# A change to a kernel

A Trainium2 kernel in raw Bass. Each change is traced through the code before it is run; then its result is given, and at the end why.

## The inputs

From the reference program:

~~~python
kernel_name = 'mk_flamingo_gated_d1_seqx_r4_4389c5'
~~~

The reference program's inputs, by name, type and shape:

~~~text
x: float32 [8, 256, 256]
ctx_1024: float32 [8, 256, 256]
mask_BxS2_bf1: bool [8, 256]
mask_BxSxS2_bf1: bool [8, 256, 256]
g_xattn: float32 [1]
g_ffn: float32 [1]
L0_xattn_Wq: float32 [256, 256]
L0_xattn_Wk: float32 [256, 256]
L0_xattn_Wv: float32 [256, 256]
L0_xattn_Wo: float32 [256, 256]
L0_xattn_bo: float32 [256]
L0_ffn_clip_x: float32 [1]
L0_ffn_clip_down: float32 [1]
L0_ffn_w_gate: float32 [704, 256]
L0_ffn_w_up: float32 [704, 256]
L0_ffn_w_down: float32 [256, 704]
~~~

## The kernel

This version passes the check below. Parts that the changes do not touch are left out, as marked.

~~~python
from contextlib import ExitStack
import concourse.bass as bass
from concourse import mybir
P = 128
ALU = mybir.AluOpType
ACT = mybir.ActivationFunctionType
AX = mybir.AxisListType
F32 = mybir.dt.float32
BF16 = mybir.dt.bfloat16
U8 = mybir.dt.uint8
I8 = mybir.dt.int8
MAGIC = 12582912.0
QMAX = 127.0
MASKED = 1e30
EPS = 1e-5
class Chain:
    def __init__(self, engine, sem):
        self.engine, self.sem, self.base, self.n = engine, sem, 0, 0
# ... lines 19 to 24 left out
    def step(self, instruction):
        self.then(instruction)
        self.wait()
    def loop(self, i, per_iteration):
        self.before = self.base + self.n
# ... lines 30 to 34 left out
def flamingo_block(nc, x, ctx_in, mask_rows, mask_full, g_xattn, g_ffn, Wq, Wk, Wv, Wo, bo,
                   clip_x, clip_down, w_gate, w_up, w_down, out):
    B, S, E = x.shape
    I = w_gate.shape[0]
    H = 16
    D = E // H
    EC = E // P
    QC = S // P
    NT = B * QC
    T = B * S
    IC = -(-I // P)
    ILAST = I - (IC - 1) * P
    GROUPS = H // 4
    TERM_GROUPS = ((0, 3, 0), (3, 2, 1), (5, 1, 2))
    HI, MID, LO = (0, 2), (1, 1), (2, 0)
    KR = 6 * D
    KM = KR + 2
    HH = H // 2
    NB = S // 32
    NCH = 4
    CW = T // NCH
# ... lines 56 to 68 stand in the diff
                  for places in (PE_AT, PE_LAST))
    RING += [None] * (-len(RING) % 3)
    POOL_CHUNKS, DVE_CHUNKS = (1, 4), (0, 2, 3, 5)
    SCALE = float(D) ** -0.5
    assert E == 2 * P and S == 2 * P and D == 16 and CW == 512
# ... lines 74 to 77 left out
    with ExitStack() as stack:
        def sb(name, shape, dt=F32):
            return stack.enter_context(nc.sbuf_tensor(name, shape, dt))
        def pb(name, shape, dt=F32):
            return stack.enter_context(nc.psum_tensor(name, shape, dt))
        def sem(name):
            return stack.enter_context(nc.semaphore(name))
        x_rows = sb("x_rows", [P, NT, E])
        w_t = sb("w_t", [P, 4, EC, E])
        v_all = sb("v_all", [P, NT, E])
        v_cur = sb("v_cur", [P, 2, QC, H, 2 * D])
# ... lines 89 to 97 left out
        ident_f = sb("ident_f", [P, P])
        ident_b = sb("ident_b", [P, P], BF16)
        ones_f = sb("ones_f", [P, P])
        tg_bo = sb("tg_bo", [P, E])
        wd_scale = sb("wd_scale", [P, E])
        wd_diag = sb("wd_diag", [P, EC, P])
        neg_max = sb("neg_max", [P, 2, QC, H])
        max_f = sb("max_f", [HH, 2, S])
        max_parts = sb("max_parts", [HH, 2, 2, S], BF16)
        rec = sb("rec", [P, 2, NB])
        stats1 = sb("stats1", [P, 2, QC, 6])
        mv1 = sb("mv1", [P, 2, QC, 2])
# ... lines 110 to 120 stand in the diff
        mask_all = sb("mask_all", [P, 1])
        full_rows = sb("full_rows", [P, 1], mybir.dt.int32)
        pad_u8 = sb("pad_u8", [NT, P], U8)
# ... lines 124 to 129 left out
        w_scale = sb("w_scale", [P, 2 * IC + EC])
        w_inv = sb("w_inv", [P, 2 * IC + EC])
        w_scale_x = sb("w_scale_x", [P, 2 * IC])
        h_max = sb("h_max", [P, NCH * IC])
        big = sb("big", [P, IC * T])
        words = 2 * H * S // 2
        q_st = big[:, 0:words].bitcast(BF16).rearrange("p (a h s) -> p a h s", a=2, h=H)
        k_st = big[:, words:2 * words].bitcast(BF16).rearrange("p (a h s) -> p a h s", a=2, h=H)
        ctx_rows = big[:, 2 * words:2 * words + 2 * QC * E].rearrange("p (a c e) -> p a c e", a=2, c=QC)
        qk_st = big[:, 0:2 * words].bitcast(BF16).rearrange("p (w a h s) -> p w a h s", w=2, a=2, h=H)
# ... lines 140 to 153 left out
        turned = part(2 * S, True).rearrange("p (g j r) -> p g j r", g=2, j=NB)
        att = part(S).rearrange("p (j g d) -> p j g d", j=NB, g=2)
        att_t = part(2 * EC * S).rearrange("p (a c s) -> p a c s", a=2, c=EC)
# ... lines 157 to 162 stand in the diff
        up_scaled = part(CW)
        h_int = wgu_rows[:].rearrange("p g c e -> p (g c e)").bitcast(I8).rearrange(
            "p (b c t) -> p b c t", b=B, c=IC)
# ... lines 166 to 168 left out
        bank_a = pb("bank_a", [P, 3, 512])
        bank_b = pb("bank_b", [P, 4, 512])
        bank_o = pb("bank_o", [P, 512])
        bank_m = bank_a[:, 2]
        spare = (bank_o, bank_m)
# ... lines 174 to 181 left out
        idents, consts, ones_rows = sem("idents"), sem("consts"), sem("ones_rows")
# ... lines 183 to 187 left out
        stats_done, rstd_done, xn_ready = sem("stats_done"), sem("rstd_done"), sem("xn_ready")
# ... lines 189 to 196 left out
        diag_ready, diag_done, wd_scale_ready = sem("diag_ready"), sem("diag_done"), sem("wd_scale_ready")
# ... lines 198 to 201 left out
        pv_done, turn_done = sem("pv_done"), sem("turn_done")
# ... lines 203 to 205 left out
        out_scaled_done = sem("out_scaled_done")
        means_done, hat_done = sem("means_done"), sem("hat_done")
        row_done = sem("row_done")
# ... lines 209 to 215 stand in the diff
        h_int_ready, hq_ready = sem("h_int_ready"), sem("hq_ready")
        down_done, y_scaled, x2_stored = sem("down_done"), sem("y_scaled"), sem("x2_stored")
        out_last, summed, row_sum, stored_act = sem("out_last"), sem("summed"), sem("row_sum"), sem("stored_act")
        dve_chain, pool_chain = sem("dve_chain"), sem("pool_chain")
        G, CLIP, TG, EXPC, SIG = (scal[:, n:n + 2] for n in (0, 2, 4, 6, 8))
        AMAX, S_X, INV_X, HMAX, S_H, INV_H, OUT_S, PSUM_, PALL, TMP, TMP2 = (scal[:, n:n + 1] for n in range(10, 21))
        block = stack.enter_context(nc.Block())
        def tiles(b):
            return slice(QC * b, QC * b + QC) if isinstance(b, int) else bass.ds(b * QC, QC)
        def tile(t):
            return slice(t, t + 1) if isinstance(t, int) else bass.ds(t, 1)
# ... lines 227 to 230 left out
        def ring_bank(b, what):
            return bank_a[:, ring_of(b).index(what) % 3]
        def ring_free(b, what, known):
            ring = ring_of(b)
            i = ring.index(what)
            while True:
                i -= 3
                if i < 0:
                    ring, b, known = RING, b - 1, known - 1
                    i += len(ring)
                if known < 0:
                    return (mf_done, 1) if i % 3 == 2 else None
                before = ring[i]
                if before == "max_tr":
# ... lines 245 to 251 left out
        def at_head(places, h, b, p, known=B, ahead=True):
# ... lines 253 to 270 left out
        def alone(engine):
            engine.sem_inc(carrier, 1)
# ... lines 273 to 277 left out
        def _(sp):
# ... lines 279 to 311 left out
            def max_rows(b, p, half):
                sp.wait_ge(mp_done, 2 * b + half + 1)
                for k in range(2):
                    sp.dma_start(q_st[KR + k:KR + k + 1, p, HH * half:HH * half + HH],
                                 max_parts[:, half, k]).then_inc(max_in[half], 16)
            for b in range(B):
# ... lines 318 to 330 left out
                if 2 <= b <= 5:
                    first, half = divmod(b - 2, 2)
# ... lines 333 to 335 left out
            def step(b, p, i=None, ahead=True, after=True):
                max_rows(b, p, 1)
                if isinstance(b, int) and b < 2:
                    sp.wait_ge(parts_out[p], 16 + 16 * B // 2)
                for quarter in range(4):
                    if quarter == 2 and ahead:
                        max_rows(b + 1, 1 - p, 0)
                    if after:
                        sp.wait_ge(s_done, H * b + 4 * quarter + 4)
                        stack_load(b + 2, p, quarter)
# ... lines 346 to 349 left out
            step(7, 1, ahead=False, after=False)
            sp.wait_ge(scale_ready, 1)
# ... lines 352 to 363 left out
        def _(pool):
            chain = Chain(pool, pool_chain)
            pool.memset(ident_f[:], 0.0).then_inc(idents, 1)
            pool.memset(ident_b[:], 0.0).then_inc(idents, 1)
            pool.wait_ge(idents, 2)
# ... lines 369 to 392 stand in the diff
            def lo_parts(b, p):
                for w in range(2):
                    pool.wait_ge(mid_done, 2 * b + w + 1)
                    pool.tensor_tensor(parts[:, p, w, LO[w]], resid[:, p, w], parts[:, p, w, MID[w]],
                                       ALU.subtract).then_inc(lo_done, 1)
# ... lines 398 to 404 stand in the diff
                chain.loop(i, 10)
                project(i * 2, 0)
# ... lines 407 to 410 left out
            for f in range(EC):
                for k in range(EC):
                    cols = slice(k * P, (k + 1) * P)
                    done = pool.tensor_copy(w_rows[:, 0, f, cols].rearrange("p (n g d) -> p n g d", n=4, g=2),
                                            w_rows[:, 3, f, cols].rearrange("p (g n d) -> p n g d", g=2, n=4))
            done.then_inc(wo_ordered, 1)
            def v_copy(b, p):
                alone(pool)
                pool.tensor_copy(v_cur[:, p, :, :, 0:D],
                                 v_all[:, tiles(b)].rearrange("p c (h d) -> p c h d", h=H)).then_inc(v_ready, 1)
            def max_split(b, half):
                pool.wait_ge(mf_done, 2 * b + half + 1)
                alone(pool)
                chain.step(pool.tensor_copy(max_parts[:, half, 0], max_f[:, half]))
                pool.tensor_tensor(max_parts[:, half, 1], max_f[:, half], max_parts[:, half, 0],
                                   ALU.subtract).then_inc(mp_done, 1)
            def second_rstd(b, p):
                pool.wait_ge(means_done, b + 1)
                alone(pool)
                rstd(newton[:, 2], mv2_now[:, p, :, 1], newton[:, 0], newton[:, 1], rs2[:, tiles(b)]).then_inc(rs2_ready, 1)
            def hat(b, p):
                pool.wait_ge(v_ready, b + 1)
                chain.step(pool.tensor_scalar(minus_mean[:, p], mv2_now[:, p, :, 0], -1.0, 0.0, ALU.mult, ALU.add))
                pool.wait_ge(rs2_ready, b + 2)
# ... lines 435 to 438 left out
                done.then_inc(hat_done, 1)
            def residual(b, c):
                pool.wait_ge(x_res_ready, b + 1)
                pool.wait_ge(out_scaled_done, QC * b + c + 1)
# ... lines 443 to 445 left out
            def scale_heads(b, pair):
# ... lines 447 to 449 left out
                pool.tensor_tensor(att[:].rearrange("p j g d -> p g j d"), turned[:, :, :, 0:D],
                                   rec[:].unsqueeze(3).to_broadcast([P, 2, NB, D]), ALU.mult).then_inc(scaled_done, 1)
            def add_bias(b):
                pool.tensor_tensor(x_rows[:, tiles(b)], x_rows[:, tiles(b)],
                                   tg_bo[:].unsqueeze(1).to_broadcast([P, QC, E]), ALU.add
                                   ).then_inc(x_res_ready, 1)
            def step(b, p):
                if b:
                    pool.wait_ge(max_in[1], 32 * b)
                max_split(b, 1)
                if b >= 3:
                    hat(b - 3, 1 - p)
                if b:
                    scale_heads(b - 1, 1)
                    pool.wait_ge(pv_done, GROUPS * b)
                v_copy(b + 1, 1 - p)
                if b >= 2:
                    residual(b - 2, 1)
                add_bias(b)
                pool.wait_ge(max_in[0], 32 * (b + 1))
                max_split(b + 1, 0)
                if b:
                    residual(b - 1, 0)
                scale_heads(b, 0)
                if 2 <= b < B - 2:
                    second_rstd(b - 2, p)
# ... lines 476 to 484 left out
            pool.wait_ge(v_stored, B + 1)
            for b in range(B - 1):
# ... lines 487 to 505 stand in the diff
            pool.wait_ge(pad_zero, 2)
            def over_scale(n):
                pool.tensor_scalar(x_int[:, n].rearrange("p t e -> p (t e)"), hats(n), INV_X, 0.0, ALU.mult, ALU.add
                                   ).then_inc(pool_x, 1)
            def quantise(n):
                over_scale(n)
                pool.wait_ge(pool_x, n)
                pool.tensor_copy(xq_b[:, n], x_int[:, n]).then_inc(xq_ready, 1)
            pool.wait_ge(scale_ready, 1)
            quantise(1)
            for n in range(NCH):
                for m, c in enumerate(POOL_CHUNKS):
                    pool.wait_ge(silu_done, n * IC + c + 4)
                    pool.wait_ge(up_copied, 2 * n + m + 2)
                    pool.tensor_tensor(h_all[:, c, n * CW:(n + 1) * CW], up_scaled[:], silu[:, 1], ALU.mult
# ... lines 521 to 525 left out
                    elif n < 2:
                        pool.wait_ge(pool_x, n + 2)
                        pool.tensor_copy(xq_b[:, n + 2], x_int[:, n + 2]).then_inc(xq_ready, 1)
            pool.wait_ge(x2_stored, 16 * ONTO)
            for b in range(ONTO):
                pool.wait_ge(y_scaled, b + 5)
                pool.dma_start(out_dram[:, tiles(b)], v_all[:, tiles(b)], accum_op=ALU.add).then_inc(summed, 16)
# ... lines 533 to 537 left out
        def _(act):
# ... lines 539 to 553 left out
            def xt_copy(b, p):
                act.wait_ge(xt_done, b + 1)
                act.activation(xn_t[:, p], bank_b[:, p], ACT.Copy).then_inc(xn_t_ready, 1)
            def project(b, p, j, ahead=True, pieces=(0, 0, 0), middle=None, first=None):
                for w, done in enumerate((q_done, k_done)):
# ... lines 559 to 561 left out
                    act.activation(parts[:, p, w, HI[w]], bank_a[:, w], ACT.Copy).then_inc(hi_done, 1)
# ... lines 563 to 568 left out
                for w in range(2):
                    act.wait_ge(res_done, 2 * b + w + 3)
                    act.activation(parts[:, p, w, MID[w]], resid[:, p, w], ACT.Copy).then_inc(mid_done, 1)
                    if w == 0:
                        act.wait_ge(v_done, b + 1)
                        act.activation(v_all[:, tiles(b)], bank_o[:].rearrange("p (c e) -> p c e", c=QC), ACT.Copy
                                       ).then_inc(v_stored, 1)
                if ahead:
# ... lines 577 to 585 left out
            def max_copy(b, half, start=False):
                act.wait_ge(mt_done, 2 * b + half + 1)
                if not start:
                    act.wait_ge(mp_done, 2 * b + half - 1)
                src = bank_m if start and not half else ring_bank(b - 1 + half, "max_tr" if half else "next_max_tr")
                act.activation(max_f[:, half], src[0:HH, 0:S], ACT.Copy).then_inc(mf_done, 1)
# ... lines 592 to 594 left out
            def round_weights(first, last):
                if last > first:
                    act.wait_ge(w_scaled, 1)
                for rows, whole, n, r in weight_pieces[first:last]:
                    act.activation(whole, rows, ACT.Copy, scale=w_inv[0:r, n:n + 1]).then_inc(w_rounded, 1)
            def widen_weights(whole, to, rounded):
                act.wait_ge(w_rounded, rounded)
                act.activation(to, whole, ACT.Copy).then_inc(w_whole, 1)
# ... lines 603 to 619 stand in the diff
                t = bass.ds(b * (2 * QC), 2 * QC)
                act.activation(mask_bias[:, t], mask_u8[:, t], ACT.Identity, scale=MASKED, bias=minus_masked[:]
                               ).then_inc(mask_ready, 1)
# ... lines 623 to 627 left out
            act.activation(EXPC, CLIP, ACT.Exp, scale=-1.0).then_inc(tanhs, 1)
# ... lines 629 to 632 left out
            project(6, 0, 3, ahead=False, pieces=(2, 3, 5))
            project(7, 1, 3, ahead=False, pieces=(5, 6, 8), middle=lambda: max_copy(0, 0, True))
            def exp(b, h):
                act.wait_ge(s_done, H * b + h + 1)
                if b:
                    act.wait_ge(pv_done, GROUPS * (b - 1) + h // 4 + 1)
                act.activation(probabilities(h), ring_bank(b, ("exp", h)).rearrange("p (c s) -> p c s", c=QC), ACT.Exp,
                               scale=SCALE).then_inc(exp_done, 1)
            def scaled_out(b, c, bank):
# ... lines 642 to 645 left out
                act.activation(out_scaled[:, c], bank[:, 0:E], ACT.Copy, scale=gate_x[:, t:t + 1]
                               ).then_inc(out_scaled_done, 1)
            def ffn_weights(n):
                act.wait_ge(wq_tr, n + 1)
                bank = bank_b[:, n % 2].bitcast(BF16)
                if n < 9:
                    c = 2 * (n - 6)
                    w = 2 if n < 8 else 1
                    act.activation(wd_t[:, c:c + w], bank[:, 0:w * E].rearrange("p (c e) -> p c e", c=w),
                                   ACT.Copy).then_inc(wq_ready, 1)
                else:
                    act.activation(wd_t[0:ILAST, IC - 1], bank[0:ILAST, 0:E], ACT.Copy).then_inc(wq_ready, 1)
            def other(what, b, of, start=False):
                if what == "max":
                    max_copy(b, 1, start)
                elif what == "next_max":
                    max_copy(b + 1, 0)
                else:
                    scaled_out(of, min(what[1], 1), ring_bank(b, ("out", what[1])))
            def step(b, p, ahead=True):
                if b == 0:
                    act.wait_ge(parts_out[0], 16 + 16 * B // 2)
                for h in range(H):
                    exp(b, h)
                    for what, of, _ in at_head(ACT_AT if ahead else ACT_LAST, h, b, p, b, ahead):
                        other(what, b, of, b == 0)
                    weights_beside(b, h)
            for b in range(7):
                step(b, b % 2)
            step(7, 1, ahead=False)
# ... lines 676 to 681 stand in the diff
            for c in range(QC):
                t = (B - 1) * QC + c
# ... lines 684 to 696 stand in the diff
            def silus(n, copy=True):
                for c in range(IC):
                    u = n * IC + c
# ... lines 700 to 702 left out
                    act.activation(silu[0:r, c % 3], bank_b[0:r, c % 3], ACT.Silu,
                                   scale=w_scale_x[0:r, c:c + 1]).then_inc(silu_done, 1)
                    if c in POOL_CHUNKS:
                        act.wait_ge(up_done, u + 1)
                        act.activation(up_scaled[:], bank_a[:, 0], ACT.Copy, scale=w_scale_x[:, IC + c:IC + c + 1]
# ... lines 708 to 716 stand in the diff
            act.wait_ge(h_scale_ready, 1)
            act.activation(h_int[:, 0, :, P:S], h_all[:, :, P:S], ACT.Copy, scale=INV_H).then_inc(h_int_ready, 1)
            for b in range(1, B):
                act.activation(h_int[:, b], h_all[:, :, b * S:(b + 1) * S], ACT.Copy, scale=INV_H
# ... lines 721 to 725 left out
        def _(dve):
# ... lines 727 to 733 left out
            def stats(b, p, j):
                dve.wait_ge(x_in[p], j * 16 + 16)
                alone(dve)
                for c in range(QC):
                    chain.then(dve.bn_stats(stats1[:, p, c], x_rows[:, tile(b * QC + c)]))
                chain.wait()
                alone(dve)
# ... lines 741 to 746 stand in the diff
                    done = dve.tensor_scalar(xn[:, p, c], x_rows[:, tile(b * QC + c)].squeeze(1),
                                             mv1[:, p, c, 0:1], rs1[:, p, c:c + 1], ALU.subtract, ALU.mult)
# ... lines 749 to 752 left out
            def maxima(b, p, h, bank):
                dve.wait_ge(a_done, H * b + h + 1)
                dve.tensor_reduce(neg_max[:, p, :, h], bank.rearrange("p (c s) -> p c s", c=QC),
                                  axis=AX.X, op=ALU.max, negate=True).then_inc(max_done, 1)
            def residue(b, p, w):
                dve.wait_ge(hi_done, 2 * b + w + 1)
                dve.tensor_tensor(resid[:, p, w], bank_a[:, w], parts[:, p, w, HI[w]], ALU.subtract
# ... lines 760 to 769 left out
            def mask_sums(n):
                dve.wait_ge(mask_in, 16)
                t = bass.ds(n * (NT // 4), NT // 4)
                chain.then(dve.tensor_reduce(mask_sum[:, t], mask_u8[:, t], axis=AX.X, op=ALU.add))
            def weight_amax(g):
                dve.wait_ge(ffn_w_in, 80)
                chain.then(dve.tensor_reduce(w_amax[:, bass.ds(g * IC, IC - 1)], wgu_rows[:, tile(g), 0:IC - 1].squeeze(1),
                                             axis=AX.X, op=ALU.max, apply_absolute_value=True))
                chain.then(dve.tensor_reduce(w_amax[0:ILAST, bass.ds(g * IC + (IC - 1), 1)],
                                             wgu_rows[0:ILAST, tile(g), IC - 1].squeeze(1),
                                             axis=AX.X, op=ALU.max, apply_absolute_value=True))
# ... lines 781 to 786 stand in the diff
            normalise(1, 1)
            stats(2, 0, 1)
# ... lines 789 to 803 left out
            dve.tensor_reduce(mask_all[:], mask_sum[:], axis=AX.X, op=ALU.min).then_inc(all_ready, 1)
# ... lines 805 to 809 left out
            dve.tensor_scalar(tg_bo[:], tg_bo[:], TG[:, 0:1], None, ALU.mult).then_inc(tg_ready, 1)
            chain.step(dve.tensor_scalar(EXPC, EXPC, 1.0, None, ALU.add))
            chain.then(dve.reciprocal(SIG, EXPC))
            chain.step(dve.reciprocal(poison[:], poison[:]))
            chain.step(dve.tensor_scalar(poison[:], poison[:], 0.0, None, ALU.mult))
            dve.tensor_reduce(PSUM_, poison[:], axis=AX.X, op=ALU.add).then_inc(poison_sum, 1)
            dve.tensor_scalar(gate_x[:], poison[:], TG[:, 0:1], None, ALU.add).then_inc(gate_ready, 1)
            chain.step(dve.tensor_reduce(w_amax[:, 2 * IC:], wd_rows[:], axis=AX.X, op=ALU.max, apply_absolute_value=True))
            chain.step(dve.tensor_scalar(w_scale[:], w_amax[:], 1.0 / QMAX, None, ALU.mult))
            dve.reciprocal(w_inv[:], w_scale[:]).then_inc(w_scaled, 1)
# ... lines 820 to 831 left out
            def turn(b, pair, g=slice(0, 2)):
# ... lines 833 to 836 left out
                done.then_inc(turn_done, 1)
            def reciprocals(b, pair, g=slice(0, 2), turns=1, own=False):
                dve.wait_ge(turn_done, 2 * b + pair + turns)
# ... lines 840 to 856 left out
            def residual(b):
                dve.wait_ge(x_res_ready, b + 1)
                for c in range(QC):
                    t = b * QC + c
                    dve.wait_ge(wo_done, QC * b + c + 1)
                    dve.scalar_tensor_tensor(x_rows[:, t], bank_b[:, 2 + c, 0:E], gate_x[:, t:t + 1],
                                             x_rows[:, t], ALU.mult, ALU.add).then_inc(x2_done, 1)
# ... lines 864 to 867 left out
            def row_means(b, p):
                chain.wait()
                if not (isinstance(b, int) and b == 0):
                    dve.wait_ge(hat_done, b)
# ... lines 872 to 874 left out
                done.then_inc(means_done, 1)
            def row_maxima(b):
                dve.wait_ge(hat_done, b + 2)
                dve.tensor_reduce(row_max[:, tiles(b)], v_all[:, tiles(b)], axis=AX.X, op=ALU.max,
                                  apply_absolute_value=True).then_inc(row_done, 1)
            def last_row_maxima():
                dve.wait_ge(means_done, B)
# ... lines 882 to 886 left out
                dve.tensor_reduce(row_max[:, tiles(B - 1)], v_all[:, tiles(B - 1)], axis=AX.X, op=ALU.max, apply_absolute_value=True
                                  ).then_inc(row_done, 1)
# ... lines 889 to 913 left out
            def step(b, p, known=B):
                for h in range(H):
                    for what, of, q in at_head(DVE_AT, h, b, p, known):
                        other(what, of, q)
                    maxima(b + 1, 1 - p, h, bank_b[:, h % 4])
# ... lines 919 to 926 left out
            def last_step():
# ... lines 928 to 942 left out
                groups(B - 1, 1, slice(0, 1))
                row_maxima(B - 3)
                groups(B - 1, 1, slice(1, 2), 2)
# ... lines 946 to 948 left out
                statistics(B - 1)
            for b in range(B - 1):
# ... lines 951 to 977 stand in the diff
                r, u = (P if c < IC - 1 else ILAST), n * IC + c
                if c in POOL_CHUNKS:
# ... lines 980 to 982 left out
                chain.then(dve.tensor_reduce(h_max[0:r, tile(u)], h_all[0:r, c, bass.ds(n * CW, CW)], axis=AX.X, op=ALU.max,
                                             apply_absolute_value=True))
            def products(n):
                for c, maxima_of in zip(DVE_CHUNKS, ((), (0,), (2, 1), (3,))):
# ... lines 987 to 989 left out
                    dve.scalar_tensor_tensor(h_all[0:r, c, bass.ds(n * CW, CW)], up_banks[c % 3][0:r],
                                             w_scale_x[0:r, IC + c:IC + c + 1], silu[0:r, c % 3],
                                             ALU.mult, ALU.mult).then_inc(h_done, 1)
# ... lines 993 to 999 left out
            dve.tensor_reduce(TMP2, h_max[:], axis=AX.X, op=ALU.max).then_inc(amax_part, 1)
            dve.wait_ge(amax_spread, 2)
            chain.step(dve.tensor_reduce(HMAX, bank_m[:, 0:P], axis=AX.X, op=ALU.max))
            chain.step(dve.tensor_scalar(S_H, HMAX, SIG[:, 1:2], 1.0 / QMAX, ALU.mult, ALU.mult))
# ... lines 1004 to 1027 left out
            for c in range(QC):
# ... lines 1029 to 1031 left out
                dve.tensor_tensor(x_rows[:, t], x_rows[:, t], v_all[:, t], ALU.add).then_inc(out_last, 1)
        @block.tensor
        def _(pe):
            mm, tr = nc.tensor.matmul, nc.tensor.transpose
# ... lines 1036 to 1060 left out
            def max_tr(b, p, half, to, used):
                if used:
                    pe.wait_ge(*used)
                pe.wait_ge(max_done, H * b + HH * (half + 1))
# ... lines 1065 to 1067 left out
            def early_scores(h, masked):
# ... lines 1069 to 1077 left out
                for c in range(QC):
                    to = bank_b[:, h % 4, c * S:(c + 1) * S]
# ... lines 1080 to 1083 left out
            def project(b, p, j, ahead=True, between=None, first=None):
                for w, (src, ready, done) in enumerate(((xn_t, xn_t_ready, q_done), (ctx_t, ctx_t_ready, k_done))):
                    pe.wait_ge(ready, b + 1)
                    pe.wait_ge(res_done, 2 * b + w + 1)
                    for f in range(EC):
                        for k in range(EC):
                            last = mm(bank_a[:, w, f * S:(f + 1) * S], w_t[:, w, k, f * P:(f + 1) * P],
                                      src[:, p, k * S:(k + 1) * S], start=(k == 0), stop=(k == EC - 1))
                        if f == EC - 1:
                            last.then_inc(done, 1)
# ... lines 1094 to 1098 left out
                for c in range(QC):
                    for k in range(EC):
                        last = mm(bank_o[:, c * E:(c + 1) * E], ctx_t[:, p, k * S + c * P:k * S + (c + 1) * P],
                                  w_t[:, 2, k], start=(k == 0), stop=(k == EC - 1))
                    if c == QC - 1:
                        last.then_inc(v_done, 1)
# ... lines 1105 to 1137 left out
            def ffn_weights(n):
                if n == 0:
                    pe.wait_ge(w_whole, 9)
                    pe.wait_ge(max_done, B * H)
                bank = bank_b[:, n % 2].bitcast(BF16)
# ... lines 1143 to 1162 left out
            def attend(masked):
                def scores_for_max(b, p, j, h):
                    if h % 4 == 0:
                        pe.wait_ge(stack_in[p][h // 4], 48 * j + 48)
                    pe.wait_ge(max_done, H * b + h - 3)
                    for c in range(QC):
                        to = bank_b[:, h % 4, c * S:(c + 1) * S]
# ... lines 1170 to 1174 left out
                def scores_for_exp(b, p, h, known):
# ... lines 1176 to 1180 left out
                    for k in range(QC):
                        to = ring_bank(b, ("exp", h))[:, k * S:(k + 1) * S]
                        done = mm(to, k_st[0:KM, p, h, k * P:(k + 1) * P], q_st[0:KM, p, h], start=True,
                                  stop=not masked)
                        for c in range(QC if masked else 0):
                            done = mm(to[:, c * P:(c + 1) * P],
                                      mask_bias[:, tile(b * QC + c), k * P:(k + 1) * P].squeeze(1), ident_b[:],
                                      start=False, stop=(c == QC - 1))
                    done.then_inc(s_done, 1)
                def product_with_v(b, p, g, start=False):
                    if g == 0:
                        pe.wait_ge(v_ready, b + 1)
                    pe.wait_ge(exp_done, H * b + 4 * g + 4)
                    if g % 2 == 0 and not start:
                        pe.wait_ge(turn_done, 2 * b + g // 2)
                    for k in range(QC):
                        for n in range(4):
                            h = 4 * g + n
                            done = mm(bank_o[n * 2 * D:(n + 1) * 2 * D, g % 2 * S:(g % 2 + 1) * S], v_cur[:, p, k, h],
                                      probabilities(h)[:, k], start=(k == 0), stop=(k == QC - 1))
                    done.then_inc(pv_done, 1)
                def project_out(b, p, c, to, used):
# ... lines 1203 to 1205 left out
                    for f in range(EC):
                        done = mm(to[:, 0:E], att_t[:, p, f, c * P:(c + 1) * P], w_t[:, 3, f],
                                  start=(f == 0), stop=(f == EC - 1))
                    done.then_inc(wo_done, 1)
                def other(what, b, p, of, q, known):
                    if what == "max_tr":
                        max_tr(b, p, 1, ring_bank(b, what), ring_free(b, what, known))
                    elif what == "next_max_tr":
                        max_tr(b + 1, 1 - p, 0, ring_bank(b, what), ring_free(b, what, known))
# ... lines 1215 to 1222 stand in the diff
                        if h + AHEAD < H:
                            if ahead:
                                scores_for_max(b + 1, 1 - p, j + p, h + AHEAD)
                        elif after:
                            scores_for_max(b + 2, p, j + 1, h + AHEAD - H)
                        for what, of, q in at_head(PE_AT if ahead else PE_LAST, h, b, p, known, ahead):
                            other(what, b, p, of, q, known)
# ... lines 1230 to 1237 stand in the diff
                project_and_scores(7, 1, 3, HH, masked)
                pe.wait_ge(ones_rows, 1)
                pe.wait_ge(res_done, 2 * B + 2)
# ... lines 1241 to 1249 left out
                step(7, 1, 3, 7, ahead=False, after=False)
                ffn_weights(6)
                ffn_weights(7)
                pe.wait_ge(turn_done, 2 * B)
                product_with_v(7, 1, 3)
# ... lines 1255 to 1280 stand in the diff
                    for k in range(EC):
                        for t in range(CT):
# ... lines 1283 to 1302 stand in the diff
                            alone(pe)
                            for k in range(EC):
                                cols = slice(half * 2 * P, (half + 1) * 2 * P)
                                last = mm(to[:, cols], wgu_t[:, g, k, 0:P], xq_t[:, k, cols],
                                          start=(k == 0), stop=(k == EC - 1))
# ... lines 1308 to 1314 stand in the diff
                                (bank_b[0:r, c % 3], (silu_done, u + 1), gate_done),
                                (up_banks[c % 3][0:r], up_free(n, c), up_done))):
                            pe.wait_ge(*free)
                            alone(pe)
                            for k in range(EC):
                                last = mm(to, wgu_t[:, g, k, c * P:c * P + r], xq_t[:, k, bass.ds(n * CW, CW)],
                                          start=(k == 0), stop=(k == EC - 1))
                            last.then_inc(done, 1)
                        if ahead and c == 2:
# ... lines 1324 to 1328 left out
                gate_up(NCH - 1, ahead=False)
                pe.wait_ge(amax_part, 2)
                spread(bank_m[:, 0:P], TMP2).then_inc(amax_spread, 1)
                def down_tile(b, c, to):
                    pe.wait_ge(hq_ready, b + 2 if b else c + 1)
                    for f in range(IC):
                        last = mm(to, hq[:, f, bass.ds(b * S + c * P, P)], wd_t[:, f],
                                  start=(f == 0), stop=(f == IC - 1))
                    return last
                def down(b, bank):
                    pe.wait_ge(y_scaled, b + 1)
                    for c in range(QC):
                        last = down_tile(b, c, bank_b[:, bank, c * E:(c + 1) * E])
                    last.then_inc(down_done, 1)
# ... lines 1343 to 1347 left out
                down_tile(B - 1, 1, bank_a[:, 0, 0:E]).then_inc(down_done, 1)
# ... lines 1349 to 1376 left out
~~~

## The check

Each version is built for the chip and then run in the instruction-level simulator with its race detector on. The run must end, and the outputs must be finite and agree with the reference within bounds. A version can fail by a data race, a semaphore race, a deadlock, NaN or inf, wrong values, a read of memory that it has not written, or a refusal by the build. The simulator fills memory that was never written with NaN and refuses most reads of bytes that still belong to an earlier tile. The race detector takes semaphore waits and drains, with what follows from them, as order. Queue order serves between TensorE's matmuls and transposes, except in the row-tile case below; on another engine it does not order a compute instruction's write after an earlier compute instruction's read, whatever the distance. It also counts as data races, when nothing orders them, two engines on one PSUM bank and 32-partition quadrant, reads included; two matmuls from different row tiles of one tiling mode into one bank and quadrant; and two Pool instructions in which different Q7 cores both read or both write the same 16 partitions, the cores being counted from each operand's start partition. A wait on an engine's compute instruction covers its earlier compute instructions. Most reads of SBUF or PSUM bytes last written under another tensor's name are refused, padding included.

## Change 1, to the kernel above

~~~diff
--- before.py
+++ after.py
@@ -56,13 +56,13 @@
     CT = CW // P
     ONTO = 5
     AHEAD = 2
-    PE_AT = {"max_tr": 1, ("pv", 1): H + 1, ("out", 1): 2 * H + 3, "next_max_tr": 9, ("pv", 0): 9,
-             ("out", 0): H + 11}
+    PE_AT = {"max_tr": 1, ("pv", 3): H + 2, ("out", 1): 2 * H + 4, ("pv", 0): 6, "next_max_tr": 9, ("pv", 1): 10,
+             ("out", 0): H + 12, ("pv", 2): 14}
     DVE_AT = {("row_max", 0): 3 * H + 12, ("turn", 1): H + 4, ("rec", 1): H + 5, ("back", 1): H + 9,
               ("stats", 0): 2 * H + 12, ("stats", 1): 2 * H + 12, ("turn", 0): 12,
               ("rec", 0): 13, ("means", 0): 2 * H + 13, ("back", 0): H + 3}
-    ACT_AT = {"max": 1, ("scaled", 1): 2 * H + 3, "next_max": 9, ("scaled", 0): H + 11}
-    PE_LAST = {"max_tr": 1, ("pv", 1): H + 1, ("out", 1): 2 * H + 2, ("out", 0): H + 7, ("out", 2): H + 8, ("pv", 0): 10}
+    ACT_AT = {"max": 1, ("scaled", 1): 2 * H + 4, "next_max": 9, ("scaled", 0): H + 12}
+    PE_LAST = {"max_tr": 1, ("pv", 3): H + 1, ("out", 1): 2 * H + 2, ("out", 0): H + 7, ("out", 2): H + 8, ("pv", 0): 9, ("pv", 1): 10, ("pv", 2): H - 2}
     ACT_LAST = {"max": 1, ("scaled", 1): 2 * H + 2, ("scaled", 0): H + 7, ("scaled", 2): H + 8}
     RING, LAST = ([slot for h in range(H) for slot in (("exp", h), *(what for what, at in places.items() if at % H == h
                                                                    and what[0] != "pv"))]
@@ -110,11 +110,12 @@
         rs1 = sb("rs1", [P, 2, QC])
         newton = sb("newton", [P, 3, QC])
         minus_mean = sb("minus_mean", [P, 2, QC])
-        minus_half = sb("minus_half", [P, 2, QC])
-        newton_two = sb("newton_two", [P, 3, 2, QC])
+        minus_half = sb("minus_half", [P, QC])
         stats2 = sb("stats2", [P, QC, 6])
         mv2_now = sb("mv2_now", [P, 2, QC, 2])
         rs2 = sb("rs2", [P, NT])
+        rough = sb("rough", [P, 4, QC])
+        hat_t = sb("hat_t", [P, EC, CW])
         row_max = sb("row_max", [P, NT])
         scal = sb("scal", [P, 24])
         mask_sum = sb("mask_sum", [P, NT])
@@ -157,6 +158,7 @@
         out_scaled = part(QC * E).rearrange("p (c e) -> p c e", c=QC)
         p_second = part(HH * QC * S).rearrange("p (h c s) -> p h c s", h=HH, c=QC)
         x_int = part(NCH * CT * E // 4, True).bitcast(I8).rearrange("p (a t e) -> p a t e", a=NCH, t=CT)
+        first_int = x_int[:, 0].rearrange("p t e -> p (t e)").rearrange("p (k t) -> p k t", k=EC)
         xq_b = part(NCH * CT * E // 2).bitcast(BF16).rearrange("p (a t e) -> p a t e", a=NCH, t=CT)
         xq_t = part(EC * T // 2).bitcast(BF16).rearrange("p (c t) -> p c t", c=EC)
         silu = part(3 * CW).rearrange("p (a t) -> p a t", a=3)
@@ -209,7 +211,8 @@
         rs2_ready, amax_part, amax_spread, scale_ready = (
             sem("rs2_ready"), sem("amax_part"), sem("amax_spread"), sem("scale_ready"))
         poison_sum, x_over_scale, last_hat = sem("poison_sum"), sem("x_over_scale"), sem("last_hat")
-        xq_half, xq_ready, xq_tr, xq_t_ready = sem("xq_half"), sem("xq_ready"), sem("xq_tr"), sem("xq_t_ready")
+        rough_done, hat_tr, hat_t_ready, xq_first = sem("rough_done"), sem("hat_tr"), sem("hat_t_ready"), sem("xq_first")
+        xq_ready, xq_tr, xq_t_ready = sem("xq_ready"), sem("xq_tr"), sem("xq_t_ready")
         pool_h_done, up_copied, pool_x = sem("pool_h_done"), sem("up_copied"), sem("pool_x")
         gate_done, up_done, silu_done, h_done = sem("gate_done"), sem("up_done"), sem("silu_done"), sem("h_done")
         pad_zero, h_scale_ready = sem("pad_zero"), sem("h_scale_ready")
@@ -369,24 +372,25 @@
             for m in (ident_f, ident_b):
                 pool.affine_select(out=m[:], in_=m[:], compare_op=ALU.not_equal, fill=1.0, base=0,
                                    pattern=[[-1, P]], channel_multiplier=1).then_inc(idents, 1)
-            chain.step(pool.memset(minus_half[:].rearrange("p a c -> p (a c)"), -0.5))
+            chain.step(pool.memset(minus_half[:], -0.5))
             pool.sem_inc(rs2_ready, 1)
             pool.sem_inc(hat_done, 1)
             pool.memset(wd_t[ILAST:P, IC - 1], 0.0).then_inc(pad_zero, 1)
             pool.wait_ge(pad_zero, 1)
-            pool.memset(k_st[KR:KM].rearrange("r a h s -> r (a h s)").bitcast(mybir.dt.uint32), 0x3F803F80
-                        ).then_inc(ones_rows, 1)
-            pool.wait_ge(ones_rows, 1)
-            def rstd(y, var, v, t, out, half=minus_half[:, 0]):
+            def rstd(y, var, v, t, out):
                 alone(pool)
                 chain.step(pool.tensor_scalar(v, var, EPS, None, ALU.add))
-                chain.step(pool.tensor_tensor(y, v, half, ALU.pow))
+                chain.step(pool.tensor_tensor(y, v, minus_half[:], ALU.pow))
                 chain.step(pool.tensor_tensor(t, v, y, ALU.mult))
                 chain.step(pool.tensor_tensor(v, t, y, ALU.mult))
                 alone(pool)
                 chain.step(pool.tensor_scalar(t, v, -0.5, 1.5, ALU.mult, ALU.add))
                 alone(pool)
                 return pool.tensor_tensor(out, y, t, ALU.mult)
+            def rough_root(var):
+                alone(pool)
+                chain.step(pool.tensor_scalar(rough[:, 0], var, EPS, None, ALU.add))
+                pool.tensor_tensor(rough[:, 1], rough[:, 0], minus_half[:], ALU.pow).then_inc(rough_done, 1)
             def project_rstd(b, p, i=None):
                 pool.wait_ge(stats_done, b + 1)
                 rstd(rs1[:, p], mv1[:, p, :, 1], newton[:, 0], newton[:, 1], rs1[:, p]).then_inc(rstd_done, 1)
@@ -398,7 +402,13 @@
             def project(b, p, i=None):
                 project_rstd(b + 3, 1 - p)
                 lo_parts(b, p)
-            for b in range(3):
+            pool.wait_ge(stats_done, 1)
+            rough_root(mv1[:, 0, :, 1])
+            pool.wait_ge(rough_done, 1)
+            pool.memset(k_st[KR:KM].rearrange("r a h s -> r (a h s)").bitcast(mybir.dt.uint32), 0x3F803F80
+                        ).then_inc(ones_rows, 1)
+            pool.wait_ge(ones_rows, 1)
+            for b in range(1, 3):
                 project_rstd(b, b % 2)
             pool.wait_ge(rstd_done, 3)
             with pool.Fori(0, 2) as i:
@@ -487,19 +497,18 @@
                 step(b, b % 2)
             pool.wait_ge(max_in[1], 32 * (B - 1))
             max_split(B - 1, 1)
+            add_bias(B - 1)
             residual(B - 3, 1)
-            add_bias(B - 1)
+            second_rstd(B - 4, 0)
             residual(B - 2, 0)
             residual(B - 2, 1)
-            pool.wait_ge(means_done, B - 2)
-            alone(pool)
-            rstd(newton_two[:, 2], mv2_now[:, :, :, 1], newton_two[:, 0], newton_two[:, 1],
-                 rs2[:, QC * (B - 4):QC * (B - 2)].rearrange("p (a c) -> p a c", a=2), minus_half[:]).then_inc(rs2_ready, 2)
             hat(B - 4, 0)
+            second_rstd(B - 3, 1)
             hat(B - 3, 1)
             second_rstd(B - 2, 0)
             hat(B - 2, 0)
-            second_rstd(B - 1, 1)
+            pool.wait_ge(means_done, B)
+            rough_root(mv2_now[:, 1, :, 1])
             pool.wait_ge(rs2_ready, B + 1)
             pool.wait_ge(pv_done, GROUPS * B)
             pool.memset(h_all[ILAST:P, IC - 1], 0.0).then_inc(pad_zero, 1)
@@ -603,17 +612,17 @@
             def gate_up_rows(g, first, last, rounded):
                 widen_weights(wgu_int[:, g, first:last], wgu_b[:, g, first:last], rounded)
             def weights_beside(b, h):
-                if h == 1 and b < 6:
+                if h == 6 and b < 6:
                     round_weights(b + 8, b + 9)
-                if h == 1 and b in (2, 3):
+                if h == 6 and b in (2, 3):
                     gate_up_rows(b - 2, 4, 5, (5, 11)[b - 2])
-                if h == 9 and b in (0, 1):
+                if h == 14 and b in (0, 1):
                     gate_up_rows(0, 2 * b, 2 * b + 2, 2 * b + 2)
-                if h == 9 and b in (2, 3):
+                if h == 14 and b in (2, 3):
                     gate_up_rows(1, 2 * b - 4, 2 * b - 2, (8, 10)[b - 2])
-                if h == 9 and b == 4:
+                if h == 14 and b == 4:
                     widen_weights(wgu_int[0:ILAST, :, IC - 1], wgu_b[0:ILAST, :, IC - 1], 12)
-                if h == 9 and b in (5, 6):
+                if h == 14 and b in (5, 6):
                     widen_weights(wd_int[:, b - 5], wd_b[:, b - 5], b + 8)
             def mask_biases(b):
                 act.wait_ge(mask_in, 16)
@@ -676,6 +685,11 @@
             act.wait_ge(gate_ready, 1)
             for n in range(6, 10):
                 ffn_weights(n)
+            act.wait_ge(diag_done, 1)
+            act.activation(wd_scale[:], bank_o[:, 0:E], ACT.Copy).then_inc(wd_scale_ready, 1)
+            for f in range(EC):
+                act.wait_ge(hat_tr, f + 1)
+                act.activation(hat_t[:, f], bank_a[:, f], ACT.Copy).then_inc(hat_t_ready, 1)
             act.activation(scal[:, 21:22], magic[:], ACT.Silu)
             act.wait_ge(rs2_ready, B + 1)
             act.wait_ge(row_done, B)
@@ -684,13 +698,8 @@
                 done = act.activation(v_all[:, t], v_all[:, t], ACT.Copy, scale=rs2[:, t:t + 1])
             done.then_inc(last_hat, 1)
             act.wait_ge(scale_ready, 1)
-            def first_xq_copy(half):
-                act.wait_ge(xq_tr, half + 1)
-                cols = slice(half * 2 * P, (half + 1) * 2 * P)
-                act.activation(xq_t[:, :, cols], spare[half][:].bitcast(BF16).rearrange("p (k t) -> p k t", k=EC)[:, :, cols],
-                               ACT.Copy).then_inc(xq_t_ready, 1)
             def xq_copy(n):
-                act.wait_ge(xq_tr, n + 2)
+                act.wait_ge(xq_tr, n)
                 act.activation(xq_t[:, :, bass.ds(n * CW, CW)],
                                bank_m[:].bitcast(BF16).rearrange("p (k t) -> p k t", k=EC), ACT.Copy
                                ).then_inc(xq_t_ready, 1)
@@ -708,9 +717,10 @@
                                        ).then_inc(up_copied, 1)
                     if c == 3 and copy:
                         xq_copy(n + 1)
-            act.activation(x_int[:, 0, 2:4], v_all[:, 2:4], ACT.Copy, scale=INV_X).then_inc(x_over_scale, 1)
-            first_xq_copy(0)
-            first_xq_copy(1)
+            act.wait_ge(hat_t_ready, EC)
+            act.activation(first_int[:, :, 2 * P:], hat_t[:, :, 2 * P:], ACT.Copy, scale=INV_X).then_inc(x_over_scale, 1)
+            act.wait_ge(x_over_scale, 1)
+            act.activation(xq_t[:, :, 2 * P:CW], first_int[:, :, 2 * P:], ACT.Copy).then_inc(xq_t_ready, 1)
             with act.Fori(0, NCH - 1) as n:
                 silus(n)
             silus(3, copy=False)
@@ -741,6 +751,11 @@
                 for c in range(QC):
                     done = dve.bn_aggr(mv1[:, p, c], stats1[:, p, c])
                 done.then_inc(stats_done, 1)
+            def root(n, out, done):
+                dve.wait_ge(rough_done, n)
+                chain.step(dve.scalar_tensor_tensor(rough[:, 2], rough[:, 1], -0.5, rough[:, 0], ALU.mult, ALU.mult))
+                chain.step(dve.scalar_tensor_tensor(rough[:, 3], rough[:, 2], 1.0, rough[:, 1], ALU.mult, ALU.mult))
+                dve.scalar_tensor_tensor(out, rough[:, 3], 1.5, rough[:, 1], ALU.add, ALU.mult).then_inc(done, 1)
             def normalise(b, p):
                 dve.wait_ge(rstd_done, b + 1)
                 for c in range(QC):
@@ -781,6 +796,7 @@
             chain.step(dve.memset(w_amax[:], 1.0))
             chain.then(dve.memset(h_max[:], 0.0))
             stats(0, 0, 0)
+            root(1, rs1[:, 0], rstd_done)
             normalise(0, 0)
             stats(1, 1, 0)
             ctx_copy(0, 0)
@@ -951,27 +967,24 @@
                 step(b, b % 2, b)
             last_step()
             last_row_maxima()
-            dve.wait_ge(diag_done, 1)
+            last = slice((B - 1) * QC, B * QC)
+            root(2, rs2[:, last], rs2_ready)
+            dve.wait_ge(rs2_ready, B + 1)
+            dve.wait_ge(row_done, B)
+            chain.step(dve.tensor_tensor(row_max[:, last], row_max[:, last], rs2[:, last], ALU.mult))
+            dve.tensor_reduce(TMP, row_max[:], axis=AX.X, op=ALU.max).then_inc(amax_part, 1)
+            dve.wait_ge(wd_scale_ready, 1)
             chain.step(dve.tensor_reduce(PALL, bank_o[:, E:E + P], axis=AX.X, op=ALU.add))
             chain.then(dve.tensor_tensor(SIG[:, 0:1], SIG[:, 0:1], PALL, ALU.add))
-            dve.tensor_copy(wd_scale[:], bank_o[:, 0:E]).then_inc(wd_scale_ready, 1)
-            dve.wait_ge(rs2_ready, B + 1)
-            dve.wait_ge(row_done, B)
-            last = slice((B - 1) * QC, B * QC)
-            chain.step(dve.tensor_tensor(row_max[:, last], row_max[:, last], rs2[:, last], ALU.mult))
-            dve.tensor_reduce(TMP, row_max[:], axis=AX.X, op=ALU.max).then_inc(amax_part, 1)
             dve.wait_ge(amax_spread, 1)
             chain.step(dve.tensor_reduce(AMAX, bank_m[:, 0:P], axis=AX.X, op=ALU.max))
             chain.step(dve.tensor_scalar(S_X, AMAX, SIG[:, 0:1], 1.0 / QMAX, ALU.mult, ALU.mult))
             dve.reciprocal(INV_X, S_X).then_inc(scale_ready, 1)
             dve.wait_ge(scale_ready, 1)
-            def whole_x(n, t=slice(0, CT)):
-                dve.tensor_copy(xq_b[:, n, t], x_int[:, n, t]).then_inc(xq_half, 1)
-            chain.step(dve.tensor_scalar(x_int[:, 0, 0:2], v_all[:, 0:2], INV_X, None, ALU.mult))
-            whole_x(0, slice(0, 2))
+            dve.wait_ge(hat_t_ready, EC)
+            chain.step(dve.tensor_scalar(first_int[:, :, 0:2 * P], hat_t[:, :, 0:2 * P], INV_X, None, ALU.mult))
+            dve.tensor_copy(xq_t[:, :, 0:2 * P], first_int[:, :, 0:2 * P]).then_inc(xq_first, 1)
             chain.step(dve.tensor_scalar(w_scale_x[:], w_scale[:, 0:2 * IC], S_X, None, ALU.mult))
-            dve.wait_ge(x_over_scale, 1)
-            whole_x(0, slice(2, 4))
             dve.wait_ge(pad_zero, 2)
             up_banks = (bank_b[:, 3], bank_a[:, 0], bank_a[:, 1])
             def h_maximum(n, c):
@@ -1215,8 +1228,7 @@
                     elif what[0] == "out":
                         project_out(of, q, min(what[1], 1), ring_bank(b, what), ring_free(b, what, known))
                     else:
-                        for g in range(2 * what[1], 2 * what[1] + 2):
-                            product_with_v(of, q, g, known == 0 and g == 0)
+                        product_with_v(of, q, what[1], known == 0 and what[1] == 0)
                 def step(b, p, j, known=2 * B, ahead=True, after=True):
                     for h in range(H):
                         scores_for_exp(b, p, h, known)
@@ -1230,8 +1242,6 @@
                             if not ahead and what == "max_tr":
                                 ffn_weights(0)
                                 ffn_weights(1)
-                        if not ahead and h == H - 2:
-                            product_with_v(b, p, 2)
                         if not ahead and h in (6, 9, 11, 12):
                             ffn_weights({6: 2, 9: 3, 11: 4, 12: 5}[h])
                 project_and_scores(6, 0, 3, 0, masked)
@@ -1255,26 +1265,36 @@
                 ffn_weights(8)
                 for f in range(EC):
                     pe.wait_ge(at_done, 2 * B - 1 + f)
+                    if f:
+                        pe.wait_ge(hat_done, 3)
+                        pe.wait_ge(out_scaled_done, QC * (B - 1))
                     for c in range(QC):
                         done = mm(bank_b[:, 2 + c, 0:E], att_t[:, 1, f, c * P:(c + 1) * P], w_t[:, 3, f],
                                   start=(f == 0), stop=(f == EC - 1))
                         if f == EC - 1:
                             done.then_inc(wo_done, 1)
+                    if f == 0:
+                        weight_scales()
                 ffn_weights(9)
                 feed_forward()
-            def feed_forward():
-                def spread(to, column):
-                    return tr(to, column.to_broadcast([P, P]), ident_f[:])
+            def spread(to, column):
+                return tr(to, column.to_broadcast([P, P]), ident_f[:])
+            def weight_scales():
+                pe.wait_ge(turn_done, 2 * B + 1)
                 pe.wait_ge(diag_ready, 1)
                 pe.wait_ge(poison_sum, 1)
                 mm(bank_o[:, 0:E], ones_f[:], wd_diag[:].rearrange("p c e -> p (c e)"), start=True, stop=True)
                 spread(bank_o[:, E:E + P], PSUM_).then_inc(diag_done, 1)
+            def feed_forward():
+                for f in range(EC):
+                    for t in range(CT):
+                        done = tr(bank_a[:, f, t * P:(t + 1) * P], v_all[:, t, f * P:(f + 1) * P], ident_f[:])
+                    done.then_inc(hat_tr, 1)
                 pe.wait_ge(wq_ready_dve, 6)
                 pe.wait_ge(wq_ready, 4)
                 pe.wait_ge(x2_done, QC * B)
                 pe.wait_ge(amax_part, 1)
                 spread(bank_m[:, 0:P], TMP).then_inc(amax_spread, 1)
-                pe.wait_ge(wd_scale_ready, 1)
                 def xq_transpose(n):
                     pe.wait_ge(xq_ready, n)
                     bank = bank_m[:].bitcast(BF16)
@@ -1283,20 +1303,10 @@
                             done = tr(bank[:, k * CW + t * P:k * CW + (t + 1) * P], xq_b[:, n, t, k * P:(k + 1) * P],
                                       ident_b[:])
                     done.then_inc(xq_tr, 1)
-                def first_xq_transpose(half):
-                    pe.wait_ge(xq_half, half + 1)
-                    bank = spare[half][:].bitcast(BF16)
-                    for k in range(EC):
-                        for t in range(2 * half, 2 * half + 2):
-                            done = tr(bank[:, k * CW + t * P:k * CW + (t + 1) * P], xq_b[:, 0, t, k * P:(k + 1) * P],
-                                      ident_b[:])
-                    done.then_inc(xq_tr, 1)
-                first_xq_transpose(0)
-                first_xq_transpose(1)
                 up_banks = (bank_b[:, 3], bank_a[:, 0], bank_a[:, 1])
                 def first_product():
                     for half in range(2):
-                        pe.wait_ge(xq_t_ready, half + 1)
+                        pe.wait_ge(*((xq_first, 1), (xq_t_ready, 1))[half])
                         for g, (to, free, done) in enumerate(((bank_b[:, 0], (silu_done, 1), gate_done),
                                                               (up_banks[0], product_free(0, 0), up_done))):
                             pe.wait_ge(*free)
@@ -1308,7 +1318,7 @@
                             if half == 1:
                                 last.then_inc(done, 1)
                 def gate_up(n, first=0, ahead=True):
-                    pe.wait_ge(xq_t_ready, n + 2)
+                    pe.wait_ge(xq_t_ready, n + 1)
                     for c in range(first, IC):
                         r, u = (P if c < IC - 1 else ILAST), n * IC + c
                         for g, (to, free, done) in enumerate((
~~~

### Trace

1. The diff in order.
 - Attention placement: `("pv", g)` becomes one group per entry. `out` and `scaled` move to heads 4 and 12.
 - Buffers: `newton_two` goes, `minus_half` shrinks, `rough` and `hat_t` [P, EC, CW] are new, and `first_int` views `x_int[:, 0]`.
 - Semaphores: `xq_half` goes. `rough_done`, `hat_tr`, `hat_t_ready` and `xq_first` are new.
 - Pool: `rough_root`, a later `k_st` memset, and a new tail order.
 - ACT: weight work moves to heads 6 and 14. It now evacuates `bank_o` to `wd_scale` and `bank_a[:, 0:2]` to `hat_t`, and quantises half of the first chunk.
 - DVE: `root`, an earlier amax, and the other half of the first chunk. The `w_scale_x` step no longer precedes a signal that PE awaits before its first `gate_done`.
 - PE: per-group pv, early `weight_scales`, `hat_tr` transposes, `first_product` waits on `xq_first` then `xq_t_ready`, and `gate_up` waits n+1.

2. pv placement. Groups 0, 1 and 2 run at heads 6, 10 and 14, and group 3 at head 2 of the next step. They wait for `exp_done` 16b+4, +8, +12 and +16, all issued earlier. Does `turn_done` deadlock? Group 2 at head 14 needs 2b+1. DVE turns pair 0 at its head 12 after groups 0 and 1. Group 0 of the next batch at head 6 needs pair 1, turned at DVE head 4 after group 3 at head 2. `v_copy` waits `pv_done` 4b. In the last step pv3 at H+1, then 9, 10 and 14, plus the explicit `product_with_v(7, 1, 3)`, give 32. These close. The bodies of `at_head` and part of `ring_free` are left out. The PE and ACT heads for `out`/`scaled` agree (4/4, 12/12), so ring order matches.

3. Weight work on ACT. The widens number 1+1+2+2+1+1+1 = 9, all by step 6, and meet `pe.wait_ge(w_whole, 9)`. Their relative order is kept.

4. First root. `rough` [2] = -0.5·y·v, [3] = -0.5·v·y², and out = ([3]+1.5)·y, which is the same Newton step. `rstd_done` reaches 1 from DVE. Pool's b=1 needs `stats_done` 2, signalled after DVE has waited for `rstd_done` 1, so the increments are ordered. Pool's wait for 3 is met by 1+2. The loop's ten chain steps are still two times five.

5. Pool tail. `rs2_ready` is 1+4 after the loop, then 6, 7, 8, and DVE's root makes 9 = B+1. `hat(4)`, `hat(5)` and `hat(6)` wait for 6, 7 and 8. DVE's increment follows `rough_done` 2, issued after those waits. Are `newton[:, 1]` and `[:, 2]` overwritten while the last multiply reads them? Each `second_rstd` is separated from the next by a hat waiting on its `rs2_ready`. means(6) needs `hat_done` 6 from `hat(4)`, and means(7) needs 7 from `hat(5)`, so there is no cycle. The second `rough_root` follows `means_done` B, later on DVE than root 1.

6. `weight_scales` writes `bank_o` after `turn_done` 17. The turns give 14+1+2 = 17, so the last `bank_o` reader is done. The wo group is open in `bank_b[:, 2:4]`, other banks, so no start flag clears it. ACT reads after `diag_done`, and DVE reads after `wd_scale_ready`. The two never share the bank unordered.

7. `hat_tr`. PE reads `v_all` tiles 0 to 3 after `hat_done` 3 = 1+2 hats. It writes `bank_a[:, 0:2]` after `out_scaled_done` 14 and all exps. Four 128-column fp32 transposes fill 2 KiB. ACT evacuates each bank after its own `hat_tr` count. PE returns to `bank_a[:, 0]` only after `xq_t_ready` 1, later on ACT. Closed.

8. First quantisation. `first_int` holds 2×512 = 1024 bytes, equal to CT·E. DVE covers columns 0:256 and ACT 256:512 of each k, which are disjoint. Both follow `scale_ready`, which depends on PE's amax spread, so earlier readers of those bytes are finished. `xq_first` covers the DVE half and `xq_t_ready` 1 the ACT half.

9. Counts. `xq_tr` is n for chunk n, `xq_copy(n)` waits n, and `gate_up(n)` waits n+1. Chunk 1 raises `xq_t_ready` to 2. `bank_m` is free for chunk 2 since PE has waited for 2. Consistent.

10. Space. `hat_t` adds 4096 bytes per partition, and `rough` 32 against 56 removed. Several allocations are left out, so no total can be formed.

11. The removed block and its waits. The old DVE order was `chain.step(... w_scale_x[:] ...)`, then `dve.wait_ge(x_over_scale, 1)`, then `whole_x(0, slice(2, 4))` with `xq_half` 2. PE waited `xq_half` 2 before its second transpose, ACT copied after that, and the gate product followed. So `w_scale_x` preceded `gate_done` 1. The new order is `dve.tensor_copy(xq_t[:, :, 0:2 * P], ...).then_inc(xq_first, 1)` and only then `chain.step(dve.tensor_scalar(w_scale_x[:], ...))`.

12. Does anything else carry `w_scale_x` to ACT? The first reader is `act.activation(silu[0:r, c % 3], ..., scale=w_scale_x[0:r, c:c + 1])` at n=0, c=0. ACT's printed waits are `scale_ready` 1, `hat_t_ready` 2 and its own `x_over_scale` 1, all before or independent of that write. `gate_done` 1 comes from PE after `xq_first` 1 and `xq_t_ready` 1. The first is signalled by the DVE instruction before the write, the second by ACT. The step's own `dve_chain` increment is awaited by DVE only.

13. Could the left-out lines of `silus` wait on a DVE signal after the write? A DVE product itself reads `silu`, so no product signal can precede the first Silu. No initial increment is printed between `w_scale_x` and `h_maximum`. `product_free`, some of the DVE loop head and three lines of `silus` are unseen, but the old code needed no extra wait there. A wait on an engine's compute instruction covers its earlier compute instructions, not later ones. The Trainium skill's architecture page says engines are independent and that unsynchronised access to the same memory is a hazard.

14. Weighing. Attention order, semaphore counts, PSUM hand-overs and the transposed layout all close. The fault met is the DVE write of `w_scale_x` against ACT's Silu scale read, unordered on every schedule as printed. The expected report is a data race on that buffer. The doubt left is an unseen initial increment that happens to order it.

Verdict before the run: it fails with a data race (chance of passing: 27 in 100).

### Result

The version failed with a data race.

~~~text
RaceCondition: Single-core race (core 0)
READ(w_scale_x) without proper synchronization with prior op WRITE(w_scale_x) which is DVE instruction #350, but this READ is only synchronized with DVE instructions through #349.
Prior Instruction I-2448 : DVE TensorScalarPtr out=[dt.float32@w_scale_x_set:[[12, 128], [1, 12]]] in=[dt.float32@w_scale_set:[[14, 128], [1, 12]], dt.float32@scal_set+11:[[24, 128], [1, 1]]] op0=AluOpType.mult reverse0=False op1=AluOpType.bypass reverse1=False apply_transpose=False is_tensor_scalar_addr=False is_scalar_tensor_tensor=False is_tensor_tensor_scan=False negate_second_output=False  update:S[dve_chain]++1
Current Instruction I-1625 : ACT Activation wait:S[h_done]>=R[Activation_tmp_1622] out=[dt.float32@arena_set+5120:[[8192, 128], [1, 512]]] in=[dt.float32@bank_b_set:[[2048, 128], [1, 512]], 0, dt.float32@w_scale_x_set:[[12, 128], [1, 1]], 0] func=ActivationFunctionType.Silu  update:S[silu_done]++1
~~~

## Trying a fix

Steps 11 to 13 found it. DVE #350 is the `w_scale_x` write; #349, as far as ACT is synchronized, is the copy that raises `xq_first`. Placing the write before that copy puts it under `xq_first`, which PE awaits before `gate_done`, without another semaphore or wait.

~~~diff
--- before.py
+++ after.py
@@ -984,6 +984,6 @@
             dve.wait_ge(hat_t_ready, EC)
             chain.step(dve.tensor_scalar(first_int[:, :, 0:2 * P], hat_t[:, :, 0:2 * P], INV_X, None, ALU.mult))
+            chain.step(dve.tensor_scalar(w_scale_x[:], w_scale[:, 0:2 * IC], S_X, None, ALU.mult))
             dve.tensor_copy(xq_t[:, :, 0:2 * P], first_int[:, :, 0:2 * P]).then_inc(xq_first, 1)
-            chain.step(dve.tensor_scalar(w_scale_x[:], w_scale[:, 0:2 * IC], S_X, None, ALU.mult))
             dve.wait_ge(pad_zero, 2)
             up_banks = (bank_b[:, 3], bank_a[:, 0], bank_a[:, 1])
~~~

The write is finished before DVE issues the copy that raises `xq_first`. PE awaits `xq_first`, and its first gate product then releases the Silu, so every ACT read of `w_scale_x` follows. The `dve_chain` count is unchanged, and no buffer or wait is added. The remaining risk is a second fault hidden behind this race, likely in left-out lines or in numeric agreement of the new quantisation path. Chance of passing: 88 in 100.

The patched version passed the check.

The pass confirms that the moved write is ordered before ACT's scale reads; the patched version was not run on a chip. It cures the fault. It gives up the overlap of the `w_scale_x` step with PE's first half product, since `xq_first` now follows that step. That `gate_done` releases the Silu rests on left-out lines of `silus`, so it is likely, not shown. The place chosen is not the only one: anywhere after `S_X` is written and before the copy that raises `xq_first` gives the same order.

## Why change 1 failed

The rule is the check's: a read on one engine must be ordered after the other engine's write by waits or drains, directly or through a third engine, and a wait on an engine's compute instruction covers that one and its earlier compute instructions, not later ones. Before the change, the step stood ahead of `whole_x(0, slice(2, 4))`, whose `xq_half` increment PE awaited as 2.

A chip has the same missing order: the architecture page of the Trainium skill calls unsynchronised access to one memory a real hazard. If the read wins, the Silu takes whatever `w_scale_x` held before the write as its scale. In practice the PE products may hide it; not run.

The trace in hindsight. The forecast before the run was right. Steps 11 and 12 decided it, and they hold. Step 13 also rested on left-out lines of `silus` and on the old code needing no extra wait; the message shows an `h_done` wait on that Silu, and it did not cover the write. The doubt over an unseen increment is settled. Step 10 formed no space total; the version reached the race detector, so it was built. The patched version passed, so no second fault was hidden from the check.

To carry over. When a change moves the signal that releases another engine ahead of a small side computation on the same engine, list every operand the released engine reads, per-partition scales included, and find the wait that covers each write.
